# A change to a kernel

A Trainium2 kernel in Tile for eight cores. Each change is traced through the code before it is run; then its result is given, and at the end why.

## The inputs

From the reference program:

~~~python
kernel_name = 'mk_sandwich_d1_jaxref_r4_25b501'
~~~

The reference program's inputs, by name, type and shape, before any split over the cores:

~~~text
L0_attn_hidden_states: bfloat16 [16, 512, 256]
L0_attn_Wq: bfloat16 [256, 256]
L0_attn_bq: bfloat16 [256]
L0_attn_Wk: bfloat16 [256, 256]
L0_attn_bk: bfloat16 [256]
L0_attn_Wv: bfloat16 [256, 256]
L0_attn_bv: bfloat16 [256]
L0_ffn_ln_gamma: bfloat16 [256]
L0_ffn_ln_beta: bfloat16 [256]
L0_ffn_abel_w: bfloat16 [256, 256]
L0_ffn_abel_b: bfloat16 [256]
L0_ffn_moe_gate_w: bfloat16 [256, 8]
L0_ffn_moe_gate_b: bfloat16 [8]
L0_ffn_ew1: bfloat16 [8, 256, 512]
L0_ffn_eb1: bfloat16 [8, 512]
L0_ffn_ew2: bfloat16 [8, 512, 256]
L0_ffn_eb2: bfloat16 [8, 256]
L0_ffn_gens: bfloat16 [3, 256, 256]
L0_ffn_gc_w: bfloat16 [512, 1]
L0_ffn_gc_b: bfloat16 [1]
~~~

## The kernel

This version passes the check below.

~~~python
import heapq
from contextlib import ExitStack
import concourse.bass as bass
import concourse.tile as tile
from concourse import mybir
BF = mybir.dt.bfloat16
F32 = mybir.dt.float32
F32R = mybir.dt.float32r
I32 = mybir.dt.int32
A = mybir.ActivationFunctionType
OP = mybir.AluOpType
PSUM = bass.MemoryType.PSUM
X = mybir.AxisListType.X
EPS = 1e-5
NSQ = 3
NT = 15
CORES = [list(range(8))]
def input_shard_spec():
    return {"L0_attn_hidden_states": (("core_a", "core_b", "hbm"), None, None)}
S177 = 177.0 ** 0.5
X3 = 2.0 / 3
X1 = X3 * (1 + S177) / 88
X2 = X3 * (1 + S177) / 352
X4 = (-271 + 29 * S177) / (315 * X3)
X5 = 11 * (-1 + S177) / (1260 * X3)
X6 = 11 * (-9 + S177) / (5040 * X3)
X7 = (89 - S177) / (5040 * X3 ** 2)
Y2 = (857 - 58 * S177) / 630
PIECES = (((0, 0, 512, 0),),
          ((1, 0, 320, 192), (3, 0, 128, 64), (3, 320, 384, 0)),
          ((2, 192, 384, 0), (2, 0, 128, 192), (3, 384, 512, 320), (2, 384, 448, 448)))
PV = (((0, 0, 0, (0,)), (1, 2, 0, (0,)), (2, 4, 0, (0,)), (3, 6, 0, (0,))),
      ((0, 3, 0, (1,)), (1, 5, 0, (1,)), (2, 7, 1, (1, 1)), (0, 1, 0, (3,)), (2, 0, 2, (3, 0))),
      ((0, 3, 0, (2,)), (1, 0, 2, (2, 0)), (2, 1, 0, (2,)), (3, 7, 1, (2, 1)), (3, 5, 0, (3,))))
VZ = {(1, 1): 0, (2, 0): 1, (2, 1): 2, (3, 0): 3}
def kernel(tc, ins, outs):
    with ExitStack() as st:
        pass
        build(tc, ins, outs, st)
def build(tc, ins, outs, st):
    nc = tc.nc
    W = {k[3:]: v for k, v in ins.items()}
    x = W["attn_hidden_states"]
    out = outs[0]
    dve, act, pe, pool = nc.vector, nc.scalar, nc.tensor, nc.gpsimd
    cp = st.enter_context(tc.tile_pool(name="const", bufs=1))
    wp = st.enter_context(tc.tile_pool(name="work", bufs=2))
    xs = cp.tile([128, 2, 4, 256], BF, name="xs")
    wraw = cp.tile([128, 3, 2, 256], BF, name="wraw")
    def load_x(b, eng):
        eng.dma_start(out=xs[:, b, 1:4, :], in_=x[b, 64:448, :].rearrange("(t p) d -> p t d", p=128))
    def load_x0(b, eng):
        eng.dma_start(out=xs[0:64, b, 0, :], in_=x[b, 448:512, :])
        eng.dma_start(out=xs[64:128, b, 0, :], in_=x[b, 0:64, :])
    def load_w(i, n, eng):
        eng.dma_start(out=wraw[:, i], in_=W[n].rearrange("(o p) d -> p o d", p=128))
    load_x(0, nc.sync)
    load_x0(0, nc.scalar)
    load_w(0, "attn_Wq", nc.sync)
    load_w(1, "attn_Wk", nc.scalar)
    act.preload_act_table_set("natural_log_exp_and_others")
    vec = cp.tile([48, 128], BF, name="vec")
    dve.memset(vec[:], 0.0)
    nc.sync.dma_start(out=vec[4:6, :], in_=W["attn_bq"].rearrange("(m p) -> m p", p=128))
    load_w(2, "attn_Wv", nc.sync)
    bvb = cp.tile([128, 256], BF, name="bvb")
    nc.sync.dma_start(out=bvb[:], in_=W["attn_bv"].rearrange("(o d) -> o d", o=1).broadcast_to([128, 256]))
    nc.sync.dma_start(out=vec[0:2, :], in_=W["ffn_ln_gamma"].rearrange("(k p) -> k p", p=128))
    nc.sync.dma_start(out=vec[2:4, :], in_=W["ffn_ln_beta"].rearrange("(k p) -> k p", p=128))
    nc.sync.dma_start(out=vec[8:10, :], in_=W["ffn_gc_w"].rearrange("(k p) o -> k (p o)", p=128)[2:4, :])
    nc.sync.dma_start(out=vec[10:42, :], in_=W["ffn_eb1"].rearrange("e (c p) -> (e c) p", p=128))
    gens = cp.tile([128, 2, 256], BF, name="gens")
    pid = nc.sync.partition_id()
    gidx = nc.sync.snap(pid % 3, min_val=0, max_val=2)
    nc.sync.dma_start(out=gens[:], in_=W["ffn_gens"][bass.ds(gidx, 1)].rearrange("g (k p) d -> p (g k) d", p=128))
    load_x(1, nc.sync)
    load_x0(1, nc.sync)
    abw = cp.tile([128, 2, 264], BF, name="abw")
    nc.sync.dma_start(out=abw[:, :, 0:256], in_=W["ffn_abel_w"].rearrange("(k p) d -> p k d", p=128))
    nc.sync.dma_start(out=abw[:, :, 256:264], in_=W["ffn_moe_gate_w"].rearrange("(k p) d -> p k d", p=128))
    rowb = cp.tile([1, 264], BF, name="rowb")
    nc.sync.dma_start(out=rowb[:, 0:256], in_=W["ffn_abel_b"].rearrange("(o d) -> o d", o=1))
    nc.sync.dma_start(out=rowb[:, 256:264], in_=W["ffn_moe_gate_b"].rearrange("(o d) -> o d", o=1))
    gcb = cp.tile([128, 256], BF, name="gcb")
    nc.sync.dma_start(out=gcb[:], in_=W["ffn_gc_w"].rearrange("d o -> o d")[:, 0:256].broadcast_to([128, 256]))
    gcbias = cp.tile([128, 1], BF, name="gcbias")
    nc.sync.dma_start(out=gcbias[:], in_=W["ffn_gc_b"].rearrange("(o d) -> o d", o=1).broadcast_to([128, 1]))
    eb2 = cp.tile([8, 256], BF, name="eb2")
    nc.sync.dma_start(out=eb2[:], in_=W["ffn_eb2"][:, :])
    w1 = cp.tile([128, 8, 2, 512], BF, name="w1")
    w2 = cp.tile([128, 8, 4, 256], BF, name="w2")
    for g in range(4):
        es = slice(2 * g, 2 * g + 2)
        nc.sync.dma_start(out=w1[:, es], in_=W["ffn_ew1"][es].rearrange("e (k p) h -> p e k h", p=128))
        nc.sync.dma_start(out=w2[:, es], in_=W["ffn_ew2"][es].rearrange("e (c p) d -> p e c d", p=128))
    zs = nc.dram_tensor("moe_zs", [NT * 128, 256], BF)
    ys = nc.dram_tensor("moe_ys", [NT * 128, 256], F32)
    ident = cp.tile([128, 128], BF, name="ident")
    pool.memset(ident[:], 0.0)
    pool.affine_select(out=ident[:], in_=ident[:], compare_op=OP.not_equal, fill=1.0, base=0,
                       pattern=[[-1, 128]], channel_multiplier=1)
    onesr = cp.tile([1, 128], BF, name="onesr")
    dve.memset(onesr[:], 1.0)
    dz = cp.tile([128, 512], BF, name="dz")
    dve.memset(dz[:], 0.0)
    zrow = cp.tile([1, 272], BF, name="zrow")
    dve.memset(zrow[:], 0.0)
    nc.sync.dma_start(out=zs[:, :].rearrange("(s p) d -> p s d", p=128),
                      in_=dz[:, 0:256].unsqueeze(1).broadcast_to([128, NT, 256]))
    ps = st.enter_context(ExitStack())
    apl = ps.enter_context(tc.tile_pool(name="apl", bufs=1))
    scp = ps.enter_context(tc.tile_pool(name="scp", bufs=3, space=PSUM))
    ctp = ps.enter_context(tc.tile_pool(name="ctp", bufs=1, space=PSUM))
    gnp = ps.enter_context(tc.tile_pool(name="gnp", bufs=1, space=PSUM))
    gb = lambda n: gnp.tile([128, 512], F32, name=n, tag="genb")
    gbh = lambda n: gnp.tile([128, 1024], BF, name=n, tag="genb")
    sct = lambda n: scp.tile([128, 2, 512], F32, name=n, tag="sc")
    ctref = [ctp.tile([128, 512], F32, name="ct", tag="ct")]
    def warm(n, cols=512):
        p = sct("warm")
        for _ in range(n):
            pe.matmul(p[:, 0, 0:cols], lhsT=dz[:, 0:128], rhs=dz[:, 0:cols], start=True, stop=True)
    def warm_ct(n):
        for _ in range(n):
            pe.matmul(ctref[0][:, 272:512], lhsT=dz[:, 0:128], rhs=dz[:, 0:240], start=False, stop=True, skip_group_check=True)
    warm(9)
    wT = apl.tile([128, 3, 2, 256], BF, name="wT")
    NP = 4
    pbuf = [apl.tile([128, 19, 64], BF, name=f"pbuf{i}") for i in range(NP)]
    va = [apl.tile([128, 4, 16, 17], BF, name=f"va{b}") for b in range(2)]
    vz = [apl.tile([128, 4, 16, 17], BF, name=f"vz{b}") for b in range(2)]
    qT = [apl.tile([128, 2, 2, 512], BF, name=f"qT{b}") for b in range(2)]
    kT = [apl.tile([128, 2, 512], BF, name=f"kT{b}") for b in range(2)]
    xn = [apl.tile([128, 4, 256], BF, name=f"xn{b}") for b in range(2)]
    xnT = [apl.tile([128, 2, 512], BF, name=f"xnT{b}") for b in range(2)]
    iota8 = cp.tile([128, 8], F32, name="iota8")
    base8 = cp.tile([128, 8], F32, name="base8")
    ones8 = cp.tile([128, 8], F32, name="ones8")
    tri = cp.tile([128, 128], BF, name="tri")
    onesq = cp.tile([128, 128], BF, name="onesq")
    ebase = cp.tile([128, 4], F32, name="ebase")
    neghalf = cp.tile([128, 4], F32, name="neghalf")
    pool.memset(neghalf[:], -0.5)
    identx = cp.tile([128, 128], F32, name="identx")
    identf = cp.tile([128, 128], F32R, name="identf")
    qmask = cp.tile([128, 2], F32, name="qmask")
    pi = cp.tile([128, 2], mybir.dt.int32, name="pi")
    pool.iota(pi[:], pattern=[[16, 2]], base=0, channel_multiplier=1)
    dve.tensor_scalar(pi[:], pi[:], 4, 1, op0=OP.logical_shift_right, op1=OP.bitwise_and)
    dve.tensor_scalar(qmask[:], pi[:], 0, None, op0=OP.is_equal)
    def pool_setup(b):
        if b == 0:
            for t in pbuf:
                pool.memset(t[:, 0, :], 0.0)
                pool.memset(t[:, 1:19, :].rearrange("p (s c) w -> p s c w", s=2)[:, :, 8, :], 0.0)
        pool.memset(va[b][:, :, :, 16:17], 1.0)
        pool.memset(vz[b][:], 0.0)
    def pool_setup2():
        pool.iota(iota8[:], pattern=[[1, 8]], base=0, channel_multiplier=0, allow_small_or_imprecise_dtypes=True)
        pool.memset(ebase[:], 2.718281828459045)
        pool.iota(base8[:], pattern=[[128, 8]], base=0, channel_multiplier=0, allow_small_or_imprecise_dtypes=True)
        pool.memset(ones8[:], 1.0)
        pool.memset(onesq[:], 1.0)
        pool.memset(tri[:], 1.0)
        pool.affine_select(out=tri[:], in_=tri[:], compare_op=OP.is_gt, fill=0.0, base=0,
                           pattern=[[1, 128]], channel_multiplier=-1)
        pool.tensor_copy(identf[:], ident[:])
        pool.tensor_scalar(identx[:], ident[:], X4, None, op0=OP.mult)
    def prow(dst, var):
        tv = wp.tile([128, 4], F32, name="rs_e")
        pool.tensor_scalar(tv[:], var, EPS, None, op0=OP.add)
        pool.tensor_tensor(dst, tv[:], neghalf[:], op=OP.pow)
    def stats(src, n, name):
        bn = wp.tile([128, 4, 6], F32, name="bn")
        mv = wp.tile([128, 4, 2], F32, name="mv_" + name)
        for t in range(n):
            dve.bn_stats(bn[:, t, :], src(t))
        for t in range(n):
            dve.bn_aggr(mv[:, t, :], bn[:, t, :])
        return mv
    def w_transposes(i, tp):
        for k in range(2):
            for o in range(2):
                pe.transpose(tp[:, (k * 2 + o) * 128:(k * 2 + o + 1) * 128], wraw[:, i, o, k * 128:(k + 1) * 128], ident[:])
    vecT = cp.tile([128, 48], F32, name="vecT")
    vecb = cp.tile([128, 2], F32, name="vecb")
    gam = lambda k: vecT[:, k:k + 1]
    bet = lambda k: vecT[:, 2 + k:3 + k]
    eb1T = lambda e, c: vecT[:, 10 + e * 4 + c:11 + e * 4 + c]
    def xn_apply(b, t, mv, r, eng):
        eng.tensor_scalar(xn[b][:, t, :], xs[:, b, t, :], mv[:, t, 0:1], r[:, t:t + 1], op0=OP.subtract, op1=OP.mult)
    def q_evac(b, m, par, c0, n, p):
        dve.tensor_scalar(qT[b][:, par, m, c0:c0 + n], p, vecb[:, m:m + 1], qmask[:, par:par + 1], op0=OP.add, op1=OP.mult)
    def qk_mm(b, m, i, c0, n, p):
        for k in range(2):
            pe.matmul(p, lhsT=wT[:, i, k, m * 128:(m + 1) * 128], rhs=xnT[b][:, k, c0:c0 + n], start=(k == 0), stop=(k == 1))
    def bg_qk(b, m):
        p = gb("k_ps")
        qk_mm(b, m, 1, 0, 512, p[:])
        dve.tensor_copy(kT[b][:, m, :], p[:])
        yield
        p = gb("q_ps")
        qk_mm(b, m, 0, 0, 512, p[:])
        q = wp.tile([128, 512], BF, name="qtmp")
        dve.tensor_scalar(q[:], p[:], vecb[:, m:m + 1], None, op0=OP.add)
        for par in range(2):
            dve.tensor_scalar(qT[b][:, par, m, :], q[:], qmask[:, par:par + 1], None, op0=OP.mult)
    def v_part(b, tt, p):
        for u in range(2):
            t = 2 * tt + u
            for k in range(2):
                pe.matmul(p[:, u * 256:u * 256 + 256], lhsT=xnT[b][:, k, t * 128:(t + 1) * 128], rhs=wT[:, 2, k, :],
                          start=(k == 0), stop=(k == 1))
        dve.tensor_tensor(va[b][:, 2 * tt:2 * tt + 2, :, 0:16], p.rearrange("p (t h d) -> p t h d", t=2, d=16),
                          bvb[:].rearrange("p (h d) -> p h d", d=16).unsqueeze(1).broadcast_to([128, 2, 16, 16]), op=OP.add)
        for (t, up), i in VZ.items():
            if t // 2 == tt:
                lo = 64 * up
                pool.tensor_copy(vz[b][lo:lo + 64, i], va[b][lo:lo + 64, t])
    def bg_v(b):
        for tt in range(2):
            v_part(b, tt, gb("v_ps")[:])
            yield
    ctxn = [cp.tile([128, 4, 256], F32, name=f"ctxn{b}") for b in range(2)]
    rec = [cp.tile([128, 4, 4, 4], F32, name=f"rec{b}") for b in range(2)]
    units = []
    for b in range(2):
        for m in range(2):
            for par in range(2):
                for i in range(6):
                    units.append(dict(b=b, m=m, par=par, pc=i // 2, js=(2 * (i % 2), 2 * (i % 2) + 1), first=i == 0, last=i == 5))
    for i, u in enumerate(units):
        u["pb"] = pbuf[i % NP]
    def scores(us):
        lists = []
        for u in us:
            u["sc"] = sct("sc")
            for s, j in enumerate(u["js"]):
                lists.append([(u, s, j) + q for q in PIECES[u["pc"]]])
        for i in range(4):
            for lst in lists:
                if i < len(lst):
                    u, s, j, kt, c0, c1, o = lst[i]
                    b, m, par = u["b"], u["m"], u["par"]
                    pe.matmul(u["sc"][:, s, o:o + c1 - c0], lhsT=kT[b][32 * j:32 * j + 32, m, kt * 128:(kt + 1) * 128],
                              rhs=qT[b][32 * j:32 * j + 32, par, m, c0:c1], start=True, stop=True)
    def expo(u):
        act.activation(u["pb"][:, 1:19, :].rearrange("p (s c) w -> p s (c w)", s=2)[:, :, 0:512],
                       u["sc"][:], A.Exp, scale=0.25)
    def pv(u):
        b, m, par, pb = u["b"], u["m"], u["par"], u["pb"]
        if u["first"]:
            ctref[0] = ctp.tile([128, 512], F32, name="ct", tag="ct")
            pe.matmul(ctref[0][:], lhsT=dz[:, 0:128], rhs=dz[:], start=True, stop=False, skip_group_check=True)
        ct = ctref[0][:, 0:272].rearrange("p (t j d) -> p t j d", t=4, j=4)
        for s, j in enumerate(u["js"]):
            h = 8 * m + 2 * j + par
            for (qt, c, kind, src) in PV[u["pc"]]:
                c = 1 + s * 9 + c - (1 if kind == 2 else 0)
                lhs = pb[:, c:c + 2, :].rearrange("p c w -> p (c w)")
                v = va[b][:, src[0], h, :] if len(src) == 1 else vz[b][:, VZ[src], h, :]
                pe.matmul(ct[:, qt, j, :], lhsT=lhs, rhs=v, start=False, stop=True, skip_group_check=True)
        if u["last"]:
            dve.reciprocal(rec[b][:, 2 * m + par], ct[:, :, :, 16])
            dve.tensor_tensor(ctxn[b][:, :, 128 * m:128 * m + 128].rearrange("p t (j a d) -> p t j a d", j=4, a=2)[:, :, :, par, :],
                              ct[:, :, :, 0:16], rec[b][:, 2 * m + par].unsqueeze(3).broadcast_to([128, 4, 4, 16]), op=OP.mult)
    x2 = [cp.tile([128, 4, 256], F32, name=f"x2_{b}") for b in range(2)]
    zT = [cp.tile([128, 2, 512], BF, name=f"zT{b}") for b in range(2)]
    sc1 = [cp.tile([128, 4, 2], F32, name=f"sc1_{b}") for b in range(2)]
    WT = [cp.tile([8, 512], BF, name=f"WT{b}") for b in range(2)]
    Wd = [cp.tile([128, 4, 8], F32, name=f"Wd{b}") for b in range(2)]
    def mid(b, gb, gbh):
        split = False
        mv = stats(lambda t: ctxn[b][:, t, :], 4, "ln2")
        r = wp.tile([128, 4], F32, name="r_ln2")
        prow(r[:], mv[:, :, 1])
        yield 3.4
        for t in range(4):
            if split and t > 1:
                pool.tensor_scalar(x2[b][:, t, :], ctxn[b][:, t, :], r[:, t:t + 1], None, op0=OP.mult)
                pool.tensor_tensor(x2[b][:, t, :], x2[b][:, t, :], xs[:, b, t, :], op=OP.add)
            else:
                dve.scalar_tensor_tensor(x2[b][:, t, :], ctxn[b][:, t, :], r[:, t:t + 1], xs[:, b, t, :],
                                         op0=OP.mult, op1=OP.add)
        dve.scalar_tensor_tensor(sc1[b][:, :, 1], mv[:, :, 0], -1.0, r[:], op0=OP.mult, op1=OP.mult)
        yield 2.8 if split else 1.5
        mv2 = stats(lambda t: x2[b][:, t, :], 4, "ln3")
        r2 = wp.tile([128, 4], F32, name="r2")
        v2 = wp.tile([128, 4], F32, name="v2")
        pool.tensor_scalar(v2[:], mv2[:, :, 1], 1.0 + EPS, EPS * EPS, op0=OP.mult, op1=OP.add)
        pool.tensor_tensor(r2[:], v2[:], neghalf[:], op=OP.pow)
        yield 2.5
        z = wp.tile([128, 4, 256], BF, name="z")
        for t in range(4):
            (pool if split and t > 1 else dve).tensor_scalar(z[:, t, :], x2[b][:, t, :], mv2[:, t, 0:1], r2[:, t:t + 1],
                                                             op0=OP.subtract, op1=OP.mult)
        prow(sc1[b][:, :, 0], mv2[:, :, 1])
        yield 2.8 if split else 1.6
        tp = gbh("ztp")
        for k in range(2):
            for t in range(4):
                pe.transpose(tp[:, k * 512 + t * 128:k * 512 + (t + 1) * 128], z[:, t, k * 128:(k + 1) * 128], ident[:])
        for k in range(2):
            dve.tensor_scalar(zT[b][:, k, :], tp[:, k * 512:k * 512 + 512], gam(k), bet(k), op0=OP.mult, op1=OP.add)
        yield 2.0
        lg = gb("lg")
        for t in range(4):
            o = lg[:, t * 8:t * 8 + 8]
            for k in range(2):
                pe.matmul(o, lhsT=zT[b][:, k, t * 128:(t + 1) * 128], rhs=abw[:, k, 256:264], start=(k == 0), stop=False)
            pe.matmul(o, lhsT=onesr[:], rhs=rowb[:, 256:264], start=False, stop=True)
        L = wp.tile([128, 4, 8], F32, name="L")
        dve.tensor_copy(L[:], lg[:, 0:32].rearrange("p (t e) -> p t e", e=8))
        mx = wp.tile([128, 4, 8], F32, name="mx")
        mi = wp.tile([128, 4, 8], mybir.dt.uint32, name="mi")
        for t in range(4):
            dve.max(mx[:, t, :], L[:, t, :])
            dve.max_index(mi[:, t, :], mx[:, t, :], L[:, t, :])
        d = wp.tile([128, 4], F32, name="dd")
        dve.tensor_tensor(d[:], mx[:, :, 1], mx[:, :, 0], op=OP.subtract)
        dve.tensor_scalar(d[:], d[:], -80.0, None, op0=OP.max)
        dx = wp.tile([128, 4], F32, name="dx")
        pool.tensor_tensor(dx[:], ebase[:], d[:], op=OP.pow)
        ww = wp.tile([128, 4, 2], F32, name="ww")
        s = wp.tile([128, 4], F32, name="ds")
        pool.tensor_scalar(s[:], dx[:], 1.0, None, op0=OP.add)
        idf = wp.tile([128, 4, 2], F32, name="idf")
        pool.tensor_copy(idf[:], mi[:, :, 0:2])
        yield 4
        dve.reciprocal(ww[:, :, 0], s[:])
        dve.tensor_tensor(ww[:, :, 1], ww[:, :, 0], dx[:], op=OP.mult)
        oh = wp.tile([128, 4, 2, 8], F32, name="oh")
        ohw = wp.tile([128, 4, 2, 8], F32, name="ohw")
        Wb = wp.tile([128, 4, 8], BF, name="Wb")
        dve.tensor_tensor(oh[:], idf[:].unsqueeze(3).broadcast_to([128, 4, 2, 8]),
                          iota8[:].unsqueeze(1).unsqueeze(1).broadcast_to([128, 4, 2, 8]), op=OP.is_equal)
        dve.tensor_tensor(ohw[:], oh[:], ww[:].unsqueeze(3).broadcast_to([128, 4, 2, 8]), op=OP.mult)
        dve.tensor_tensor(Wd[b][:], ohw[:, :, 0, :], ohw[:, :, 1, :], op=OP.add)
        dve.tensor_copy(Wb[:], Wd[b][:])
        yield 1.4
        wt_ps = gbh("wt_ps")
        for t in range(4):
            pe.transpose(wt_ps[0:8, t * 128:(t + 1) * 128], Wb[:, t, :], ident[:])
        dve.tensor_copy(WT[b][:], wt_ps[0:8, 0:512])
        if b == 0:
            dve.tensor_copy(w0[:], ww[:])
            yield from route(z, oh, gb, gbh)
    w0 = cp.tile([128, 4, 2], F32, name="w0")
    slot = cp.tile([128, 4, 2], I32, name="slot")
    ovexp = cp.tile([1, 8], I32, name="ovexp")
    zg = cp.tile([128, NT + 1, 256], BF, name="zg")
    zgT = cp.tile([128, 2, (NT + 1) * 128], BF, name="zgT")
    def route(z, oh, gb, gbh):
        M = wp.tile([128, 4, 8], BF, name="M")
        dve.tensor_tensor(M[:], oh[:, :, 0, :], oh[:, :, 1, :], op=OP.add)
        yield 0.5
        rk = gb("rk")
        for t in range(4):
            o = rk[:, t * 8:t * 8 + 8]
            pe.matmul(o, lhsT=tri[:], rhs=M[:, t, :], start=True, stop=(t == 0))
            for s in range(t):
                pe.matmul(o, lhsT=onesq[:], rhs=M[:, s, :], start=False, stop=(s == t - 1))
        for t in range(4):
            pe.matmul(rk[:, 32:40], lhsT=onesq[:], rhs=M[:, t, :], start=(t == 0), stop=(t == 3))
        ni = wp.tile([128, 8], I32, name="ni")
        dve.tensor_scalar(ni[:], rk[:, 32:40], 127.0, None, op0=OP.add)
        dve.tensor_scalar(ni[:], ni[:], 7, None, op0=OP.logical_shift_right)
        ov = wp.tile([128, 8], F32, name="ov")
        dve.tensor_scalar(ov[:], ni[:], 1.0, 1.0, op0=OP.max, op1=OP.subtract)
        end = wp.tile([128, 8], F32, name="end")
        dve.tensor_tensor_scan(end[:], ones8[:], ov[:], 0.0, op0=OP.mult, op1=OP.add)
        dl = wp.tile([128, 8], F32, name="dl")
        dve.tensor_tensor(dl[:], end[:], ov[:], op=OP.subtract)
        dve.tensor_scalar(dl[:], dl[:], 128.0, 896.0, op0=OP.mult, op1=OP.add)
        dve.tensor_tensor(dl[:], dl[:], base8[:], op=OP.subtract)
        r3 = rk[:, 0:32].rearrange("p (t e) -> p t e", e=8)
        bc = lambda a: a[:].unsqueeze(1).broadcast_to([128, 4, 8])
        pos = wp.tile([128, 4, 8], F32, name="pos")
        dve.scalar_tensor_tensor(pos[:], r3, 128.0, bc(dl), op0=OP.is_ge, op1=OP.mult)
        dve.tensor_tensor(pos[:], r3, pos[:], op=OP.add)
        dve.tensor_tensor(pos[:], pos[:], bc(base8), op=OP.add)
        ps_ = wp.tile([128, 4, 2, 8], F32, name="ps_")
        dve.tensor_tensor(ps_[:], oh[:], pos[:].unsqueeze(2).broadcast_to([128, 4, 2, 8]), op=OP.mult)
        sf = wp.tile([128, 4, 2], F32, name="sf")
        dve.tensor_reduce(sf[:], ps_[:], axis=X, op=OP.add)
        dve.tensor_copy(slot[:], sf[:])
        cmp = wp.tile([1, 8, 8], F32, name="cmp")
        dve.tensor_tensor(cmp[:], end[0:1, :].unsqueeze(1).broadcast_to([1, 8, 8]),
                          iota8[0:1, :].unsqueeze(2).broadcast_to([1, 8, 8]), op=OP.is_le)
        oe = wp.tile([1, 8], F32, name="oe")
        dve.tensor_reduce(oe[:], cmp[:], axis=X, op=OP.add)
        dve.tensor_scalar(ovexp[:], oe[:], 7.0, None, op0=OP.min)
        prev = []
        for k in range(2):
            for t in range(4):
                i = pool.indirect_dma_start(out=zs[:, :], out_offset=bass.IndirectOffsetOnAxis(ap=slot[:, t, k:k + 1], axis=0),
                                            in_=z[:, t, :], in_offset=None)
                for q in prev:
                    tc.declare_no_dep(i.ins, q, reason="each token and choice has its own row")
                prev.append(i.ins.name)
        yield 11
        zv = zs[:, :].rearrange("(s p) d -> p s d", p=128)
        for g in range(4):
            n = min(4, NT - 4 * g)
            nc.sync.dma_start(out=zg[:, 4 * g:4 * g + n, :], in_=zv[:, 4 * g:4 * g + n, :])
    def gathered(gbh):
        for g in range(4):
            n = min(4, NT - 4 * g)
            tp = gbh("zgtp")
            for k in range(2):
                for s in range(n):
                    pe.transpose(tp[:, k * 512 + s * 128:k * 512 + (s + 1) * 128], zg[:, 4 * g + s, k * 128:(k + 1) * 128], ident[:])
            for k in range(2):
                dve.tensor_scalar(zgT[:, k, g * 512:g * 512 + n * 128], tp[:, k * 512:k * 512 + n * 128], gam(k), bet(k),
                                  op0=OP.mult, op1=OP.add)
            yield 1.5
    Rx = cp.tile([128, 2, 264], BF, name="Rx")
    ex_all = cp.tile([128, 8, 512], F32R, name="ex_all")
    mine = cp.tile([128, 512], F32R, name="mine")
    epl = ps.enter_context(tc.tile_pool(name="epl", bufs=1))
    et = lambda n: epl.tile([128, 512], F32R, name=n)
    k_ = lambda t: t.rearrange("p (k c) -> p k c", k=2)
    def prod(gb, lT, r):
        p = gb("ex_ps")
        for m in range(2):
            for k in range(2):
                pe.matmul(p[:, m * 256:(m + 1) * 256], lhsT=k_(lT)[:, k, m * 128:(m + 1) * 128], rhs=k_(r)[:, k, :],
                          start=(k == 0), stop=(k == 1))
        return p[:]
    def expm_local():
        g2d = gens[:].rearrange("p k c -> p (k c)")
        B, BT, A2, A2T = et("eB"), et("eBT"), et("eA2"), et("eA2T")
        xB, U, P1, P1T, Cm, E, DT, t1 = (et(n) for n in ("exB", "eU", "eP1", "eP1T", "eC", "eE", "eDT", "et1"))
        dve.tensor_scalar(B[:], g2d, 2.0 ** -NSQ, None, op0=OP.mult)
        pool.tensor_scalar(xB[:], g2d, X1 * 2.0 ** -NSQ, None, op0=OP.mult)
        tp = gbh("gtp")
        for k in range(2):
            for o in range(2):
                pe.transpose(tp[:, (k * 2 + o) * 128:(k * 2 + o + 1) * 128], gens[:, o, k * 128:(k + 1) * 128], ident[:])
        dve.tensor_scalar(BT[:], tp[:, 0:512], 2.0 ** -NSQ, None, op0=OP.mult)
        pool.tensor_scalar(U[:], g2d, X5 * 2.0 ** -NSQ, None, op0=OP.mult)
        for k in range(2):
            blk = U[:, k * 256 + k * 128:k * 256 + k * 128 + 128]
            pool.tensor_tensor(blk, blk, identx[:], op=OP.add)
        yield
        p = prod(gb, BT[:], B[:])
        dve.tensor_copy(A2[:], p)
        pool.tensor_scalar(t1[:], A2[:], X6, None, op0=OP.mult)
        pool.tensor_tensor(U[:], U[:], t1[:], op=OP.add)
        yield
        p = prod(gb, B[:], BT[:])
        dve.tensor_copy(A2T[:], p)
        dve.scalar_tensor_tensor(Cm[:], A2[:], X2, xB[:], op0=OP.mult, op1=OP.add)
        yield
        p = prod(gb, A2T[:], Cm[:])
        dve.scalar_tensor_tensor(E[:], p, X7, U[:], op0=OP.mult, op1=OP.add)
        yield
        p = prod(gb, Cm[:], A2T[:])
        dve.scalar_tensor_tensor(DT[:], A2T[:], X3, p, op0=OP.mult, op1=OP.add)
        dve.scalar_tensor_tensor(P1[:], A2[:], Y2, B[:], op0=OP.mult, op1=OP.add)
        yield
        F, FT = [A2, xB], [A2T, U]
        p = prod(gb, DT[:], E[:])
        dve.tensor_tensor(F[0][:], p, P1[:], op=OP.add)
        dve.scalar_tensor_tensor(P1T[:], A2T[:], Y2, BT[:], op0=OP.mult, op1=OP.add)
        yield
        p = prod(gb, E[:], DT[:])
        dve.tensor_tensor(FT[0][:], p, P1T[:], op=OP.add)
        yield
        for s in range(NSQ):
            a, n = s % 2, (s + 1) % 2
            if s < NSQ - 1:
                p = prod(gb, FT[a][:], F[a][:])
                dve.scalar_tensor_tensor(F[n][:], F[a][:], 2.0, p, op0=OP.mult, op1=OP.add)
                yield
            p = prod(gb, F[a][:], FT[a][:])
            dst = FT[n] if s < NSQ - 1 else mine
            dve.scalar_tensor_tensor(dst[:], FT[a][:], 2.0, p, op0=OP.mult, op1=OP.add)
            yield
        for k in range(2):
            blk = mine[:, k * 256 + k * 128:k * 256 + k * 128 + 128]
            dve.tensor_tensor(blk, blk, ident[:], op=OP.add)
        with tc.collective(replica_groups=CORES, shared_outs=[ex_all[:]], sems=1) as cc:
            (recv,) = cc.sems
            cc.remote_dma_broadcast_einops(ex_all[:], mine[:], remote_sem=recv, repeat="R p f -> S p R f")
            cc.wait_inc(recv, 16, acquire=[ex_all[:]])
    def expm_join(gb, et):
        ET = lambda g: ex_all[:, g, :]
        E2, G = et("jE2"), et("jG")
        p = gb("ex_ps")
        for k in range(2):
            for o in range(2):
                pe.matmul(p[:, k * 256 + o * 128:k * 256 + o * 128 + 128], lhsT=k_(ET(2))[:, o, k * 128:(k + 1) * 128],
                          rhs=identf[:], start=True, stop=True)
        dve.tensor_copy(E2[:], p[:])
        yield
        v = gcf
        for g in (2, 1, 0):
            p = gb("ex_ps")
            for m in range(2):
                for k in range(2):
                    pe.matmul(p[:, 2 * m:2 * m + 2], lhsT=k_(ET(g))[:, k, m * 128:(m + 1) * 128], rhs=v[:, 2 * k:2 * k + 2],
                              start=(k == 0), stop=(k == 1))
            if g:
                v = cp.tile([128, 4], F32R, name=f"jv{g}")
                dve.tensor_copy(v[:], p[:, 0:4])
            else:
                pv_ = p[:, 0:4].rearrange("p (k a) -> p k a", a=2)[:, :, 0:1]
                dve.tensor_copy(Rx[:, :, 256:257], pv_)
                dve.tensor_tensor(Rx[:, :, 257:258], pv_, Rx[:, :, 256:257], op=OP.subtract)
            yield
            if g:
                p = prod(gb, ET(g - 1), E2[:] if g == 2 else G[:])
                if g == 2:
                    dve.tensor_copy(G[:], p)
                else:
                    dve.tensor_copy(Rx[:, :, 0:256], k_(p))
                yield
    gcf = cp.tile([128, 4], F32R, name="gcf")
    pool_setup(0)
    pool_setup2()
    pool_setup(1)
    mv = stats(lambda t: xs[:, 0, (t + 1) % 4, :], 4, "ln1")
    rt = wp.tile([128, 4], F32, name="rs_t")
    r = wp.tile([128, 4], F32, name="r_ln1")
    dve.tensor_scalar(rt[:], mv[:, :, 1], EPS, None, op0=OP.add)
    act.activation(rt[:], rt[:], A.Ln)
    act.activation(r[:], rt[:], A.Exp, scale=-0.5)
    def w_t(i, eng):
        p = sct("wt")[:, 0, 0:256].bitcast(BF)
        w_transposes(i, p)
        o_ = wT[:, i].rearrange("p k d -> p (k d)")
        if eng is act:
            act.activation(o_, p, A.Copy)
        else:
            dve.tensor_copy(o_, p)
    w_t(0, act)
    w_t(1, act)
    warm(4, 256)
    tpv = sct("tp")[:, 0, :].bitcast(BF).rearrange("p (k t) -> p k t", k=2)
    for i, t in enumerate((1, 2, 3, 0)):
        dve.tensor_scalar(xn[0][:, t, :], xs[:, 0, t, :], mv[:, i, 0:1], r[:, i:i + 1], op0=OP.subtract, op1=OP.mult)
        for k in range(2):
            pe.transpose(tpv[:, k, t * 128:(t + 1) * 128], xn[0][:, t, k * 128:(k + 1) * 128], ident[:])
    vt = gbh("vt")
    pe.transpose(vt[:, 0:8], vec[0:8, :], ident[0:8, 0:8])
    dve.tensor_copy(xnT[0][:, 0, :], tpv[:, 0, :])
    act.activation(xnT[0][:, 1, :], tpv[:, 1, :], A.Copy)
    dve.tensor_copy(vecb[:], vt[:, 4:6])
    warm(2)
    pq = sct("qk0")
    qk_mm(0, 0, 1, 0, 512, pq[:, 0, :])
    act.activation(kT[0][:, 0, :], pq[:, 0, :], A.Copy)
    qk_mm(0, 0, 0, 0, 512, pq[:, 1, :])
    q_evac(0, 0, 0, 0, 512, pq[:, 1, :])
    scores(units[0:2])
    q_evac(0, 0, 1, 0, 512, pq[:, 1, :])
    w_t(2, dve)
    pv0 = sct("v0")
    for tt in range(2):
        v_part(0, tt, pv0[:, tt, :])
    def bg_front1():
        vt = gbh("vt")
        pe.transpose(vt[:, 0:48], vec[:], ident[0:48, 0:48])
        dve.tensor_copy(vecT[:], vt[:, 0:48])
        dve.tensor_copy(gcf[:].rearrange("p (k a) -> p k a", a=2), vt[:, 8:10].unsqueeze(2).broadcast_to([128, 2, 2]))
        yield
        mv = stats(lambda t: xs[:, 1, t, :], 4, "ln1")
        r = wp.tile([128, 4], F32, name="r_ln1")
        prow(r[:], mv[:, :, 1])
        yield 3.5
        for t in range(4):
            xn_apply(1, t, mv, r, dve if t < 2 else pool)
        yield 3
        tp = gbh("tp")
        for k in range(2):
            for t in range(4):
                pe.transpose(tp[:, k * 512 + t * 128:k * 512 + (t + 1) * 128], xn[1][:, t, k * 128:(k + 1) * 128], ident[:])
        dve.tensor_copy(xnT[1][:].rearrange("p k t -> p (k t)"), tp[:])
    heap = []
    seq = [0]
    done = [0]
    def task(t, gap, gen):
        heapq.heappush(heap, (t, seq[0], gap, gen))
        seq[0] += 1
    def fill(until):
        n = 0
        while heap and heap[0][0] < until:
            t, _, gap, gen = heapq.heappop(heap)
            d = next(gen, "end")
            if d != "end":
                n += 1
                task(t + (d or gap), gap, gen)
        return n
    NS = len(units) // 2
    ex, mid0 = expm_local(), mid(0, gb, gbh)
    fr, qk01, qk10, v1, qk11 = bg_front1(), bg_qk(0, 1), bg_qk(1, 0), bg_v(1), bg_qk(1, 1)
    plan_a = {0: fr, 1: qk01, 2: qk01, 3: ex, 4: ex, 5: ex, 6: fr, 7: ex, 8: qk10, 9: qk10, 10: v1, 11: v1,
              12: ex, 13: ex, 14: qk11, 15: qk11, 17: mid0, 18: mid0, 20: mid0, 21: mid0}
    plan_b = {3: fr, 4: fr, 5: ex, 7: ex, 9: ex, 11: ex, 12: mid0, 13: mid0, 14: mid0, 15: mid0, 16: ex, 17: ex, 18: ex}
    with tc.manual_schedule(engines={mybir.EngineType.PE, mybir.EngineType.Activation, mybir.EngineType.DVE}):
        for p in range(NS + 1):
            if p < NS:
                for u in units[2 * p:2 * p + 2]:
                    expo(u)
            if p:
                pv(units[2 * p - 2])
                pv(units[2 * p - 1])
            for plan in (plan_a, plan_b):
                if p in plan:
                    next(plan[p], None)
                else:
                    warm_ct(3 if p > 0 else 0)
                if plan is plan_a and p + 1 < NS:
                    scores(units[2 * p + 2:2 * p + 4])
    for g in (fr, qk01, qk10, v1, qk11, ex, mid0):
        for _ in g:
            pass
    ps.close()
    ffn(locals())
def ffn(v):
    tc, nc, st, cp = v["tc"], v["nc"], v["st"], v["cp"]
    dve, act, pe, pool = v["dve"], v["act"], v["pe"], v["pool"]
    zT, abw, rowb, onesr, gcb, gcbias = (v[n] for n in ("zT", "abw", "rowb", "onesr", "gcb", "gcbias"))
    w1, w2, eb2, WT, Wd, Rx, x2, sc1, ident, eb1T, out = (
        v[n] for n in ("w1", "w2", "eb2", "WT", "Wd", "Rx", "x2", "sc1", "ident", "eb1T", "out"))
    hp = st.enter_context(tc.tile_pool(name="hp", bufs=2, reuse_waits="tile"))
    fp = st.enter_context(tc.tile_pool(name="fp", bufs=1, reuse_waits="tile"))
    hps = st.enter_context(tc.tile_pool(name="hps", bufs=2, space=PSUM, reuse_waits="tile"))
    yps = st.enter_context(tc.tile_pool(name="yps", bufs=2, space=PSUM, reuse_waits="tile"))
    gps = st.enter_context(tc.tile_pool(name="gps", bufs=2, space=PSUM, reuse_waits="tile"))
    gb = lambda n: gps.tile([128, 512], F32, name=n, tag="genb")
    gbh = lambda n: gps.tile([128, 1024], BF, name=n, tag="genb")
    hgb = cp.tile([128, 1], F32, name="hgb")
    dve.tensor_scalar(hgb[:], gcbias[:], 0.5, None, op0=OP.mult)
    ab = [fp.tile([128, 4, 256], F32, name=f"ab{b}") for b in range(2)]
    gla = [fp.tile([128, 4], F32, name=f"gla{b}") for b in range(2)]
    acc = [fp.tile([128, 4, 256], F32, name=f"acc{b}") for b in range(2)]
    accb = [fp.tile([128, 4, 256], BF, name=f"accb{b}") for b in range(2)]
    fin = [fp.tile([128, 4, 256], BF, name=f"fin{b}") for b in range(2)]
    def layer1(hf, e):
        b, c0 = hf // 2, 256 * (hf % 2)
        p = hps.tile([128, 4, 256], F32, name="h_ps", tag="h")
        for c in range(4):
            for k in range(2):
                pe.matmul(p[:, c, :], lhsT=w1[:, e, k, c * 128:(c + 1) * 128], rhs=zT[b][:, k, c0:c0 + 256],
                          start=(k == 0), stop=(k == 1))
        h = hp.tile([128, 4, 256], BF, name="h", bufs=4)
        for c in range(4):
            act.activation(h[:, c, :], p[:, c, :], A.Gelu, bias=eb1T(e, c))
        return h
    def layer2(hf, e, h):
        b = hf // 2
        p = yps.tile([128, 2, 256], F32, name="y_ps", tag="y")
        for u in range(2):
            for c in range(4):
                pe.matmul(p[:, u, :], lhsT=h[:, c, u * 128:(u + 1) * 128], rhs=w2[:, e, c, :],
                          start=(c == 0), stop=(c == 3))
        if e == 0:
            q = gb("eb2_ps")
            for u in range(2):
                t = 2 * (hf % 2) + u
                pe.matmul(q[:, u * 256:u * 256 + 256], lhsT=WT[b][:, t * 128:(t + 1) * 128], rhs=eb2[:], start=True, stop=True)
            t = 2 * (hf % 2)
            act.activation(acc[b][:, t:t + 2, :].rearrange("p t d -> p (t d)"), q[:], A.Copy)
        for u in range(2):
            t = 2 * (hf % 2) + u
            dst = acc[b] if e < 7 else accb[b]
            dve.scalar_tensor_tensor(dst[:, t, :], p[:, u, :], Wd[b][:, t, e:e + 1], acc[b][:, t, :],
                                     op0=OP.mult, op1=OP.add)
    PE_ACT = [mybir.EngineType.PE, mybir.EngineType.Activation]
    ovexp, zgT, slot, ys, w0 = (v[n] for n in ("ovexp", "zgT", "slot", "ys", "w0"))
    exps = list(range(8)) + list(nc.values_load_multi_w_load_instructions(
        ovexp[0:1, 0:NT - 8], engines=PE_ACT, min_val=0, max_val=7,
        skip_runtime_bounds_check_because="clamped to 7 when written, a count is not negative")[1])
    def sparse1(i):
        p = hps.tile([128, 4, 256], F32, name="h_ps", tag="h")
        h = hp.tile([128, 4, 256], BF, name="h", bufs=4)
        us = [u for u in range(2) if 2 * i + u < NT]
        for u in us:
            j = 2 * i + u
            e = exps[j]
            for c in range(4):
                for k in range(2):
                    w = w1[:, e, k, c * 128:(c + 1) * 128] if j < 8 else w1[:, bass.ds(e, 1), k, c * 128:(c + 1) * 128]
                    pe.matmul(p[:, c, u * 128:u * 128 + 128], lhsT=w,
                              rhs=zgT[:, k, j * 128:(j + 1) * 128], start=(k == 0), stop=(k == 1))
            for c in range(4):
                bias = eb1T(e, c) if j < 8 else v["vecT"][:, bass.ds(e * 4 + (10 + c), 1)]
                act.activation(h[:, c, u * 128:u * 128 + 128], p[:, c, u * 128:u * 128 + 128], A.Gelu, bias=bias)
        return h
    def sparse2(i, h):
        p = yps.tile([128, 2, 256], F32, name="y_ps", tag="y")
        us = [u for u in range(2) if 2 * i + u < NT]
        for u in us:
            j = 2 * i + u
            for c in range(4):
                w = w2[:, j, c, :] if j < 8 else w2[:, bass.ds(exps[j], 1), c, :]
                pe.matmul(p[:, u, :], lhsT=h[:, c, u * 128:u * 128 + 128], rhs=w, start=(c == 0), stop=(c == 3))
        n = len(us)
        y = hp.tile([128, 2, 256], F32, name="ysb", bufs=3)
        dve.tensor_copy(y[:, 0:n, :], p[:, 0:n, :])
        nc.sync.dma_start(out=ys[256 * i:256 * i + 128 * n, :].rearrange("(u p) d -> p u d", p=128), in_=y[:, 0:n, :])
    def combine():
        for hf in range(2):
            q = gb("eb2_ps")
            for u in range(2):
                t = 2 * hf + u
                pe.matmul(q[:, u * 256:u * 256 + 256], lhsT=WT[0][:, t * 128:(t + 1) * 128], rhs=eb2[:], start=True, stop=True)
            act.activation(acc[0][:, 2 * hf:2 * hf + 2, :].rearrange("p t d -> p (t d)"), q[:], A.Copy)
            yield 1
        for t in range(4):
            for k in range(2):
                yg = hp.tile([128, 256], F32, name="yg", bufs=8)
                pool.indirect_dma_start(out=yg[:], out_offset=None, in_=ys[:, :],
                                        in_offset=bass.IndirectOffsetOnAxis(ap=slot[:, t, k:k + 1], axis=0))
                yield 1 if k or t else 3
                dve.scalar_tensor_tensor((accb if k else acc)[0][:, t, :], yg[:], w0[:, t, k:k + 1], acc[0][:, t, :],
                                         op0=OP.mult, op1=OP.add)
        yield from finals(0)
        yield from finals(1)
    def abel(b, t):
        p = gb("ab_ps")
        for k in range(2):
            pe.matmul(p[:, 0:256], lhsT=zT[b][:, k, t * 128:(t + 1) * 128], rhs=abw[:, k, 0:256], start=(k == 0), stop=False)
        pe.matmul(p[:, 0:256], lhsT=onesr[:], rhs=rowb[:, 0:256], start=False, stop=True)
        act.activation(ab[b][:, t, :], p[:, 0:256], A.Gelu)
        junk = hp.tile([128, 256], F32, name="junk")
        dve.scalar_tensor_tensor(junk[:], ab[b][:, t, :], 0.5, gcb[:], op0=OP.mult, op1=OP.mult, accum_out=gla[b][:, t:t + 1])
        dve.tensor_tensor(gla[b][:, t:t + 1], gla[b][:, t:t + 1], hgb[:], op=OP.add)
    def final(b, t):
        tp = gbh("mT_ps")
        for k in range(2):
            pe.transpose(tp[:, k * 128:(k + 1) * 128], accb[b][:, t, k * 128:(k + 1) * 128], ident[:])
        mT = hp.tile([128, 256], BF, name="mT")
        act.activation(mT[:], tp[:, 0:256], A.Copy)
        yield
        p = gb("r_ps")
        for k in range(2):
            pe.matmul(p[:, 0:258], lhsT=mT[:, k * 128:(k + 1) * 128], rhs=Rx[:, k, 0:258], start=(k == 0), stop=(k == 1))
        th = hp.tile([128, 1], F32, name="th")
        gb_ = hp.tile([128, 1], F32, name="gbias")
        dve.scalar_tensor_tensor(gb_[:], p[:, 257:258], 0.5, gla[b][:, t:t + 1], op0=OP.mult, op1=OP.add)
        act.activation(th[:], p[:, 256:257], A.Tanh, bias=gb_[:], scale=0.5)
        d = hp.tile([128, 256], F32, name="dmix")
        dve.tensor_tensor(d[:], p[:, 0:256], ab[b][:, t, :], op=OP.subtract)
        gate = hp.tile([128, 1], F32, name="gate")
        dve.tensor_scalar(gate[:], th[:], 0.5, 0.5, op0=OP.mult, op1=OP.add)
        dve.scalar_tensor_tensor(d[:], d[:], gate[:], ab[b][:, t, :], op0=OP.mult, op1=OP.add)
        yield
        o = hp.tile([128, 256], F32, name="omix")
        dve.scalar_tensor_tensor(o[:], x2[b][:, t, :], sc1[b][:, t, 0:1], d[:], op0=OP.mult, op1=OP.add)
        bn = hp.tile([128, 6], F32, name="bnf")
        mv = hp.tile([128, 2], F32, name="mvf")
        dve.bn_stats(bn[:], o[:])
        dve.bn_aggr(mv[:], bn[:])
        r3 = hp.tile([128, 1], F32, name="r3")
        pool.tensor_scalar(r3[:], mv[:, 1:2], EPS, None, op0=OP.add)
        pool.tensor_tensor(r3[:], r3[:], v["neghalf"][:, 0:1], op=OP.pow)
        yield
        c_ = hp.tile([128, 1], F32, name="cfin")
        dve.scalar_tensor_tensor(c_[:], mv[:, 0:1], -1.0, r3[:], op0=OP.mult, op1=OP.mult)
        dve.tensor_tensor(c_[:], c_[:], sc1[b][:, t, 1:2], op=OP.add)
        o2 = hp.tile([128, 256], F32, name="o2")
        act.activation(o2[:], o[:], A.Identity, scale=r3[:], bias=c_[:])
        dve.tensor_tensor(fin[b][:, t, :], o2[:], x2[b][:, t, :], op=OP.add)
    def send(hf):
        b, t0 = hf // 2, 2 * (hf % 2)
        every = hp.tile([128, 8, 512], BF, name="every", bufs=2)
        with tc.collective(replica_groups=CORES, shared_outs=[every[:]], sems=1) as cc:
            (recv,) = cc.sems
            cc.remote_dma_broadcast_einops(every[:], fin[b][:, t0:t0 + 2, :].rearrange("p t d -> p (t d)"), remote_sem=recv,
                                           repeat="R p f -> S p R f")
            cc.wait_inc(recv, 16, acquire=[every[:]])
        ev = every[:].rearrange("p r (t d) -> p r t d", t=2)
        ov = out.rearrange("(r b) s d -> b s r d", b=2)[b]
        for u in range(2):
            t = t0 + u
            if t == 0:
                nc.sync.dma_start(out=ov[448:512], in_=ev[0:64, :, 0, :])
                nc.sync.dma_start(out=ov[0:64], in_=ev[64:128, :, 0, :])
            else:
                nc.sync.dma_start(out=ov[64 + 128 * (t - 1):64 + 128 * t], in_=ev[:, :, u, :])
    def finals(hf):
        b, t0 = hf // 2, 2 * (hf % 2)
        g = [final(b, t0), final(b, t0 + 1)]
        for w in (0.6, 1.2, 1.2, 0.6):
            for q in g:
                next(q, None)
                yield w
        send(hf)
    mid1 = v["mid"](1, gb, gbh)
    def abels(b):
        for t in range(4):
            abel(b, t)
            yield
    hs = [(-1, i) for i in range(8)] + [(hf, e) for hf in range(2, 4) for e in range(8)]
    heap, task, fill = v["heap"], v["task"], v["fill"]
    heap.clear()
    hpt = lambda n: fp.tile([128, 512], F32R, name=n)
    for _ in abels(0):
        pass
    for _ in v["gathered"](gbh):
        pass
    task(0, 1, mid1)
    task(8, 1.2, v["expm_join"](gb, hpt))
    task(22, 0.7, abels(1))
    SF = 2.15
    pend = []
    for i, (hf, e) in enumerate(hs):
        h = layer1(hf, e) if hf >= 0 else sparse1(e)
        pend.append((hf, e, h))
        if len(pend) > 2:
            q = pend.pop(0)
            if q[0] < 0:
                sparse2(q[1], q[2])
            else:
                layer2(*q)
            if q[1] == 7:
                task(i * SF + 1.5, 1, combine() if q[0] < 0 else finals(q[0]))
        fill(i * SF)
    fill(1e9)
    for q in pend:
        layer2(*q)
    for _ in finals(3):
        pass
~~~

## The check

Each version is built for the chip and then run in the instruction-level simulator with its race detector on. The run must end, and the outputs must be finite and agree with the reference within bounds. A version can fail by a data race, a semaphore race, a deadlock, NaN or inf, wrong values, a read of memory that it has not written, or a refusal by the build. The simulator fills memory that was never written with NaN and refuses most reads of bytes that still belong to an earlier tile. Tile gives a tile its slot at its first write; tiles of one tag take their slots in the order in which the code first writes them, while other ready work may be reordered; a deadlock over slots is found when the kernel is built.

## Change 1, to the kernel above

~~~diff
--- before.py
+++ after.py
@@ -122,7 +122,7 @@
             pe.matmul(p[:, 0, 0:cols], lhsT=dz[:, 0:128], rhs=dz[:, 0:cols], start=True, stop=True)
     def warm_ct(n):
         for _ in range(n):
-            pe.matmul(ctref[0][:, 272:512], lhsT=dz[:, 0:128], rhs=dz[:, 0:240], start=False, stop=True, skip_group_check=True)
+            pe.matmul(ctref[0][:, 272:512], lhsT=dz[:, 0:128], rhs=dz[:, 0:240], start=True, stop=True, skip_group_check=True)
     warm(9)
     wT = apl.tile([128, 3, 2, 256], BF, name="wT")
     NP = 4
@@ -251,7 +251,7 @@
         b, m, par, pb = u["b"], u["m"], u["par"], u["pb"]
         if u["first"]:
             ctref[0] = ctp.tile([128, 512], F32, name="ct", tag="ct")
-            pe.matmul(ctref[0][:], lhsT=dz[:, 0:128], rhs=dz[:], start=True, stop=False, skip_group_check=True)
+            pe.matmul(ctref[0][:, 0:272], lhsT=dz[:, 0:128], rhs=dz[:, 0:272], start=True, stop=False, skip_group_check=True)
         ct = ctref[0][:, 0:272].rearrange("p (t j d) -> p t j d", t=4, j=4)
         for s, j in enumerate(u["js"]):
             h = 8 * m + 2 * j + par
@@ -570,7 +570,7 @@
         prow(r[:], mv[:, :, 1])
         yield 3.5
         for t in range(4):
-            xn_apply(1, t, mv, r, dve if t < 2 else pool)
+            xn_apply(1, t, mv, r, dve)
         yield 3
         tp = gbh("tp")
         for k in range(2):
@@ -595,9 +595,11 @@
     NS = len(units) // 2
     ex, mid0 = expm_local(), mid(0, gb, gbh)
     fr, qk01, qk10, v1, qk11 = bg_front1(), bg_qk(0, 1), bg_qk(1, 0), bg_v(1), bg_qk(1, 1)
-    plan_a = {0: fr, 1: qk01, 2: qk01, 3: ex, 4: ex, 5: ex, 6: fr, 7: ex, 8: qk10, 9: qk10, 10: v1, 11: v1,
-              12: ex, 13: ex, 14: qk11, 15: qk11, 17: mid0, 18: mid0, 20: mid0, 21: mid0}
-    plan_b = {3: fr, 4: fr, 5: ex, 7: ex, 9: ex, 11: ex, 12: mid0, 13: mid0, 14: mid0, 15: mid0, 16: ex, 17: ex, 18: ex}
+    kq01, kq10, kq11 = qk01, qk10, qk11
+    plan = {0: (fr, None), 1: (kq01, fr), 2: (kq01, None), 3: (ex, None), 4: (ex, fr), 5: (fr, ex), 6: (ex, None),
+            7: (kq10, ex), 8: (kq10, ex), 9: (v1, ex), 10: (v1, ex), 11: (ex, ex), 12: (ex, mid0), 13: (ex, mid0),
+            14: (kq11, mid0), 15: (ex, mid0), 16: (kq11, None), 17: (mid0, None), 18: (mid0, None), 19: (mid0, mid0),
+            20: (mid0, None), 21: (mid0, None)}
     with tc.manual_schedule(engines={mybir.EngineType.PE, mybir.EngineType.Activation, mybir.EngineType.DVE}):
         for p in range(NS + 1):
             if p < NS:
@@ -606,12 +608,12 @@
             if p:
                 pv(units[2 * p - 2])
                 pv(units[2 * p - 1])
-            for plan in (plan_a, plan_b):
-                if p in plan:
-                    next(plan[p], None)
-                else:
-                    warm_ct(3 if p > 0 else 0)
-                if plan is plan_a and p + 1 < NS:
+            for i, g in enumerate(plan.get(p, (None, None))):
+                if g is not None:
+                    next(g, None)
+                if p and (g is None or (g is mid0 and p < 16)):
+                    warm_ct(3)
+                if i == 0 and p + 1 < NS:
                     scores(units[2 * p + 2:2 * p + 4])
     for g in (fr, qk01, qk10, v1, qk11, ex, mid0):
         for _ in g:
~~~

### Trace

**1. The diff, hunk by hunk.**
- `warm_ct`: the matmul on `ctref[0][:, 272:512]` goes from `start=False` to `start=True`. PSUM tag `ct`, one bank.
- `pv`: the opening zero matmul shrinks from 512 columns to `[:, 0:272]`.
- `bg_front1`: `xn_apply` uses `dve` for all four t instead of `pool` for t = 2, 3. It touches `xn[1]`.
- The plan: `plan_a`/`plan_b` become one `plan` of pairs, which moves the steps of `fr`, `qk10`, `v1`, `qk11`, `ex`, `mid0`.
- The loop: `warm_ct(3)` now runs for a None slot with p > 0, and additionally after a `mid0` step with p < 16.

**2. The shape of one attention group.** Units come six per (b, m, par) with `pc=i // 2`, and a trip p takes two units. At trip p, `pv(units[2 * p - 2])` and `pv(units[2 * p - 1])` process pair p-1, whose pc is (p-1) % 3. For the first group, p=1 opens ct and adds pc 0, p=2 adds pc 1, and p=3 adds pc 2 and, at `u["last"]`, reads ct. All these pv matmuls have `start=False`, so they rely on the written bits that the opener set in columns 0:272. Shrinking the opener is in itself harmless: ct is 4·4·17 = 272 columns, all covered, M=128 rows.

**3. What does `start=True` on columns 272:512 do to columns 0:272?** ct is [128, 512] F32, which is 2048 bytes per partition, exactly one bank. The Trainium skill's PSUM page states that a first matmul clears the bits, not the data, over the whole 2 KiB bank times the quadrants written, whichever bytes it writes. `lhsT=dz[:, 0:128]` gives M=128, so all four quadrants are cleared. Afterwards the bits are set only for columns 272:511. The next `start=False` matmul onto a column in 0:272 therefore overwrites instead of adding. The question is whether any `warm_ct` falls between the pv steps of a group.

**4. Running the loop.**
- p=0: `if p and ...` is false, so no warm call.
- p=1: `(kq01, fr)`, no None and no mid0, so no warm call. pv opens ct and adds pc 0.
- p=2: pv adds pc 1. Slot 0 runs kq01; slot 1 is None, so `warm_ct(3)` runs. The bits of columns 0:272 are cleared with pc 0 and pc 1 already summed.
- p=3: pv adds pc 2, now into cleared columns, then reads.

Can the order differ? PE is under `tc.manual_schedule`, and the PSUM page states that matmuls start and complete in program order. The clear precedes the pc 2 matmuls on every schedule.

Other trips mid-group (p % 3 of 1 or 2) with warming are p = 13 and 14 (mid0 below 16), 16, 17, 20, 22 and 23. Trips 3, 6, 12, 15, 18, 21 and 24 fall after the group's last read and do no such harm. Trips 4, 5, 7, 8, 10 and 11 have no None, so the second to fourth groups survive.

**5. What does ct hold at p=3?** `PV[2]` is (0,3,0,(2,)), (1,0,2,(2,0)), (2,1,0,(2,)), (3,7,1,(2,1)), (3,5,0,(3,)). Each qt gets at least one write, so the old sums of pc 0 and pc 1 are replaced. At first glance this yields a finite softmax over fewer keys, which would be wrong values only. The kind-2 entry needs a closer look.

For qt=1 the only pc 2 entry is c=0, kind 2, so `c = 1 + s * 9 + c - 1` gives 0 for s=0 and 9 for s=1. `lhs = pb[:, c:c + 2, :]` is chunk 0 or 9 followed by the first score chunk. Chunk 0 is set by `pool.memset(t[:, 0, :], 0.0)`, and chunk 9 is column 8 of the s=0 half, set by the `[:, :, 8, :]` memset. `expo` writes only `[:, :, 0:512]` of each 576-element half, so both stay zero.

The first 64 columns of lhs become output rows 0 to 63 of qt 1 (queries 128 to 191). The piece `(2, 192, 384, 0)` agrees: its first chunk is query 192. These rows therefore receive exactly 0 in all 17 columns, the denominator column 16 included. Their true sums came from `(1, 2, 0, (0,))` and `(1, 5, 0, (1,))`, both lost.

**6. Correction of the first reading in step 5: the result is not finite.** `dve.reciprocal(rec[b][:, 2 * m + par], ct[:, :, :, 16])` takes 1/0, which is inf, for rows 0 to 63 of qt 1 and all j. The next instruction multiplies `ct[:, :, :, 0:16]`, which is 0 there, by inf, giving NaN in `ctxn[0]`. `stats` over those rows in `mid` then makes the entire token NaN, through `x2`, the gate logits and the routing. Slot numbers built from NaN come later still, at the indirect DMA, so they are not the first symptom.

**7. `xn_apply` on dve.** `prow` writes r before the `yield 3.5`, Tile orders the cross-engine read, and dve can run subtract and mult on these SBUF operands. All of `xn[1]` is written before the transposes. Closed.

**8. Are the moved steps early enough and complete?**
- fr: p = 0, 1, 4, 5, which are its four segments. `xnT[1]` is written at p=5, before qk10 at 7.
- qk01: p = 1, 2; pair 6's scores are issued at p=5.
- qk10: p = 7, 8; pair 12's scores are issued at p=11. v1 runs at 9 and 10, before pv of pair 12 at p=13.
- qk11: p = 14, 16; pair 18's scores are issued at p=17, after slot 0 of that trip.
- ex: 3, 4, 5, 6, 7, 8, 9, 10, 11, 11, 12, 13, 15 is thirteen steps: seven up to FT, five squarings, one with the collective. The old plans also held thirteen.
- mid0: first at p=12 in slot 1, after pv of pair 11, the last of b=0, so `ctxn[0]` is complete. Ten steps cover it, route included.

No unwritten read arises from the new plan.

**9. Other hazards of `warm_ct`.** It writes the same ct tile that dve reads after a last unit. Tile serializes same-bank accesses of two engines within one tensor, so no collision follows.

**10. Forecast.** The certain fault is the cleared bits at p=2. It does not disturb slots or waits, so the build should go through. The first visible effect is the reciprocal of a zero denominator at p=3, inf then NaN, ahead of any comparison of values. The residual doubt is whether the simulator clears the whole bank as the chip does.

Verdict before the run: it produces NaN or inf (chance of passing: 5 in 100).

### Result

The version produced NaN or inf.

~~~text
concourse.bass_interp.WorkerFailure: Worker process crashed during simulation: 1 (exit code 1), 2 (exit code 1), 3 (exit code 1), 4 (exit code 1), 5 (exit code 1), 6 (exit code 1), 7 (exit code 1), 8 (exit code 1)
Worker 1 raised bass_rust.NonfiniteError: rec0_218 has 4096 nonfinite elements, 12.5%
(The other workers' errors are in this exception's `raised`, and on stderr.)
~~~

## Trying a fix

Steps 3 to 6 found this fault. The message names `rec0_218` as the second DVE instruction reads it, repeated over 16 columns: 128*4*4*16 = 32768 elements. Rows 0 to 63 of qt 1 over four j give 64*4 = 256 infs, times 16 is 4096, the 12.5% printed.

~~~diff
--- before.py
+++ after.py
@@ -123,5 +123,5 @@
     def warm_ct(n):
         for _ in range(n):
-            pe.matmul(ctref[0][:, 272:512], lhsT=dz[:, 0:128], rhs=dz[:, 0:240], start=True, stop=True, skip_group_check=True)
+            pe.matmul(ctref[0][:, 272:512], lhsT=dz[:, 0:128], rhs=dz[:, 0:240], start=False, stop=True, skip_group_check=True)
     warm(9)
     wT = apl.tile([128, 3, 2, 256], BF, name="wT")
~~~

With `start=False` the warming matmuls clear no bits, so columns 0:272 keep the sums of all three pieces. The narrow opener still clears the whole bank once per group, and the first warming matmul then overwrites columns 272:512 with zeros. The risk is that the simulator takes that write, onto columns the new tile has not yet written, for an accumulating read. The new plan could hide a second fault, but its step counts hold. Chance of passing: 85 in 100.

The patched version passed the check.

The run confirms that `start=False` in `warm_ct` ends the failure, and that the simulator accepts these writes on columns the narrow opener leaves unwritten. The patch cures the fault and gives up only that flag; the narrow opener, the dve hunk and the new plan stay. No run tested those hunks alone. The patched version was not run on a chip.

## Why change 1 failed

The deciding rule comes from the Trainium skill's PSUM page: a first matmul clears the written bits of the whole 2 KiB bank in every quadrant it writes, and a later matmul without that flag overwrites where the bit is clear. Before the change `warm_ct` had `start=False`, so the opener in `pv` was the only matmul that cleared this bank within a group. On a chip the failing version would lose the same bits, by the page's silicon measurements, so the result would be harmed too; no chip run is shown.

The trace in hindsight. The forecast of the trace was right. Steps 3 and 4 decided it, and step 6 carried it to 1/0, correcting step 5's finite reading. Recounted, these hold: `ex` has thirteen steps, `mid0` ten, `fr` four, and the mid-group warm trips after p=2 are 13, 14, 16, 17, 20, 22 and 23. The failing run settles step 10's doubt: the simulator clears the bits of columns that the matmul does not write. The patched version passed with the new plan in place, which agrees with step 8, and the trace named no second fault.

To carry over. When a filler matmul shares a PSUM bank with an open accumulation, check its `start` flag against the whole bank in the quadrants it writes, not only its own columns, and find which trips run it mid-group.
